# A change to a kernel

A Trainium2 kernel in Tile for eight cores. Each change is traced through the code before it is run; then its result is given, and at the end why.

## The inputs

From the reference program:

~~~python
kernel_name = 'mk_decoder_postln_d1_seqx_r8_2ad802'
~~~

The reference program's inputs, by name, type and shape, before any split over the cores:

~~~text
x: bfloat16 [32, 128, 128]
ctx_1024: bfloat16 [32, 77, 128]
L0_attn_Wq: bfloat16 [128, 128]
L0_attn_Wk: bfloat16 [128, 128]
L0_attn_Wv: bfloat16 [128, 128]
L0_attn_Wo: bfloat16 [128, 128]
L0_attn_delta: bfloat16 [128]
L0_attn_G1: bfloat16 [128, 64]
L0_attn_G2: bfloat16 [64, 128]
L0_attn_norm_w: bfloat16 [128]
L0_xattn_Wq: bfloat16 [128, 128]
L0_xattn_Wkv: bfloat16 [16, 128]
L0_xattn_Wc: bfloat16 [128, 128]
L0_ffn_router_w: bfloat16 [128, 16]
L0_ffn_router_b: bfloat16 [16]
L0_ffn_w1: bfloat16 [16, 128, 256]
L0_ffn_b1: bfloat16 [16, 256]
L0_ffn_w2: bfloat16 [16, 256, 128]
L0_ffn_b2: bfloat16 [16, 128]
~~~

## The kernel

This version passes the check below. Parts that the changes do not touch are left out, as marked.

~~~python
import numpy as np
import concourse.bass as bass
import concourse.tile as tile
from concourse import mybir
from contextlib import ExitStack
F32 = mybir.dt.float32
BF = mybir.dt.bfloat16
AF = mybir.ActivationFunctionType
OP = mybir.AluOpType
AX = mybir.AxisListType
PSUM = bass.MemoryType.PSUM
NB = 4
T = 128
D = 128
M = 77
NH = 16
E = 16
EPS = 1e-5
SHIFT = 43.668272375276551
def input_shard_spec():
    return {
        "x": (("core_a", "core_b", "hbm"), None, None),
        "ctx_1024": (("core_a", "core_b", "hbm"), None, None),
    }
class Chains:
    def __init__(self):
        self.free = {}
        self.events = {}
        self.pools = {}
        self.chains = []
    def add(self, gen, prio=0.0, t=0.0):
        c = {"g": gen, "p": prio, "r": t, "m": t, "h": None, "last": None}
        self.chains.append(c)
        self._step(c, None)
    def _step(self, c, val):
        while True:
            try:
                h = c["g"].send(val)
            except StopIteration:
                self.chains.remove(c)
                return
            val = None
            if h[0] == "set":
                self.events[h[1]] = c["m"]
            elif h[0] == "free":
                self.pools[h[1]].append((c["m"], h[2]))
            else:
                c["h"] = h
                return
    def run(self):
        while self.chains:
            best = None
            progress = False
            for c in list(self.chains):
                h = c["h"]
                if h[0] == "wait":
                    if all(e in self.events for e in h[1:]):
                        t = max(self.events[e] for e in h[1:]) + 150
                        c["r"] = max(c["r"], t)
                        c["m"] = max(c["m"], t)
                        progress = True
                        self._step(c, None)
                    continue
                if h[0] == "get":
                    continue
                opts, dep = h[1], h[2]
                for eng, dur in opts:
                    lat = 130 if eng == c["last"] else 190
                    r = max(c["r"], c["m"] + lat if dep else 0)
                    st = max(r, self.free.get(eng, 0))
                    key = (st + (dur if len(opts) > 1 else 0) + c["p"], c["p"])
                    if best is None or key < best[0]:
                        best = (key, c, eng, dur, st, r)
            if progress:
                continue
            got = False
            for c in sorted(self.chains, key=lambda c: c["p"]):
                h = c["h"]
                if h[0] == "get" and self.pools[h[1]]:
                    self.pools[h[1]].sort(key=lambda x: x[0])
                    t, tile_ = self.pools[h[1]].pop(0)
                    c["r"] = max(c["r"], t + 150)
                    c["m"] = max(c["m"], t)
                    self._step(c, tile_)
                    got = True
                    break
            if got:
                continue
            key, c, eng, dur, st, r = best
            self.free[eng] = st + dur
            c["r"] = r
            c["m"] = max(c["m"], st + dur)
            c["last"] = eng
            self._step(c, eng)
def op(eng, dur, dep=True):
    return ("op", ((eng, dur),), dep)
def alt(a, v, dep=True):
    return ("op", (("A", a), ("V", v)), dep)
def _consts():
    p = np.arange(128)
    tt = np.arange(64)
    m1 = -((p[:, None] % 64) <= tt[None, :]).astype(float)
    m2 = np.where(p[:, None] < 64, -1.0, -((p[:, None] - 64) <= tt[None, :]).astype(float))
    blk = ((p[:, None] // 64) == (p[None, :] // 64)) / 64.0
    hm4 = ((p[:, None] % 32) // 8 == np.arange(4)[None, :]).astype(float)
    rev = np.broadcast_to((77.0 - np.arange(77))[None, :], (128, 77))
    return np.concatenate([m1, m2, blk, hm4, rev], axis=1).astype(np.float32)
def kernel(tc, ins, outs):
    nc = tc.nc
    V, S, G, PE, SP = nc.vector, nc.scalar, nc.gpsimd, nc.tensor, nc.sync
    with ExitStack() as st:
        sb = st.enter_context(tc.tile_pool(name="sb", bufs=1))
        pp = st.enter_context(tc.tile_pool(name="pp", bufs=1, space=PSUM))
        st.enter_context(tc.manual_schedule())
        ch = Chains()
        ch.pools["a"] = [(0.0, pp.tile([128, 512], F32, name=f"one{i}")) for i in range(4)]
        ch.pools["b"] = [(0.0, pp.tile([128, 1024], F32, name=f"two{i}")) for i in range(2)]
        cnt = [0]
        def tmp(shape, dt=F32):
            cnt[0] += 1
            return sb.tile(list(shape), dt, name=f"t{cnt[0]}")
        def cp(eng, dst, src):
            if eng == "A":
                S.copy(dst, src)
            else:
                V.tensor_copy(dst, src)
        ident = sb.tile([128, 128], BF, name="ident")
        G.memset(ident[:], 0.0)
        G.affine_select(out=ident[:], in_=ident[:], compare_op=OP.not_equal, fill=1.0, base=0, pattern=[[-1, 128]], channel_multiplier=1)
        x_sb = sb.tile([T, NB, D], BF, name="x_sb")
        xin = ins["x"].rearrange("b t c -> t b c")
        SP.dma_start(out=x_sb[:, 0:2, :], in_=xin[:, 0:2, :])
        def load(name, shape, src=None, eng=SP, dt=BF):
            t = sb.tile(shape, dt, name="w_" + name)
            eng.dma_start(out=t[:], in_=ins[name][:, :] if src is None else src)
            return t
        Wk = load("L0_attn_Wk", [D, D], eng=S)
        S.preload_act_table_set("sigmoid_and_others")
        SP.dma_start(out=x_sb[:, 2:4, :], in_=xin[:, 2:4, :])
# ... lines 140 to 144 left out
        ctab = sb.tile([128, 64 + 64 + 128 + 4 + 77], BF, name="ctab")
        table = nc.inline_tensor(_consts(), name="ctable")
        G.dma_start(out=ctab[:], in_=table[:, :])
# ... lines 148 to 150 left out
        hm4b = ctab[:, 256:260]
        rev = ctab[:, 260:337]
        ctx = sb.tile([M, NB, D], BF, name="ctx")
        SP.dma_start(out=ctx[:], in_=ins["ctx_1024"].rearrange("b m c -> m b c"))
# ... lines 155 to 159 left out
        w1 = sb.tile([128, E, 256], BF, name="w1")
        SP.dma_start(out=w1[:], in_=ins["L0_ffn_w1"].rearrange("e h i -> h e i"))
        w1l = sb.tile([128, E, 256], BF, name="w1l")
        SP.dma_start(out=w1l[:], in_=ins["L0_ffn_w1"][:, 127, :].partition_broadcast(128))
        rw = load("L0_ffn_router_w", [128, E], eng=G, dt=F32)
        rb = load("L0_ffn_router_b", [128, E], ins["L0_ffn_router_b"][:].partition_broadcast(128), eng=G, dt=F32)
        w2 = sb.tile([128, E, 2, D], BF, name="w2")
        SP.dma_start(out=w2[:], in_=ins["L0_ffn_w2"].rearrange("e (p k) h -> p e k h", k=2))
        b2 = load("L0_ffn_b2", [E, D])
        SP.dma_start(out=w1[127:128].rearrange("p e i -> p (e i)"), in_=ins["L0_ffn_b1"].rearrange("e i -> (e i)").unsqueeze(0))
        identf = sb.tile([128, 128], F32, name="identf")
        G.memset(identf[:], 0.0)
        G.affine_select(out=identf[:], in_=identf[:], compare_op=OP.not_equal, fill=1.0, base=0, pattern=[[-1, 128]], channel_multiplier=1)
        epsc = sb.tile([128, 1], F32, name="epsc")
        V.memset(epsc[:], EPS)
        shc = sb.tile([128, 1], F32, name="shc")
        V.memset(shc[:], SHIFT)
        mhalf = sb.tile([128, 1], F32, name="mhalf")
        V.memset(mhalf[:], -0.5)
        ones = sb.tile([128, 1], BF, name="ones")
        V.memset(ones[:], 1.0)
        onef = sb.tile([128, 1], F32, name="onef")
        V.memset(onef[:], 1.0)
        flr = sb.tile([128, 64], F32, name="flr")
        V.memset(flr[:], 1e-37)
        hm4 = sb.tile([128, 4], F32, name="hm4")
        V.tensor_scalar(hm4[:], hm4b, float(8 ** -0.5), None, OP.mult)
        mvx = sb.tile([M, NB, 9], F32, name="mvx")
        V.memset(mvx[:], 1.0)
        xT = sb.tile([D, NB, T], BF, name="xT")
        f = sb.tile([128, NB, 2, 64], F32, name="f")
        P = sb.tile([128, NB, 2, 64], F32, name="P")
        R = sb.tile([128, NB, 2, 64], F32, name="R")
        sq_ = sb.tile([128, NB, T], F32, name="sigq")
        sg = sb.tile([128, NB, T], F32, name="sg")
        qs = sb.tile([128, NB, T], BF, name="qs")
        KS = sb.tile([128, NB, 3, 64], BF, name="KS")
        v = sb.tile([128, NB, D], BF, name="v")
        A = sb.tile([128, NB, 2, T], BF, name="A")
        G.memset(A[64:128, :, :, 0:64], 0.0)
        x2T = sb.tile([D, NB, T], BF, name="x2T")
        G.memset(x2T[:], 1.0)
        Won = sb.tile([128, D], BF, name="Won")
        x1 = sb.tile([T, NB, D], F32, name="x1")
        x1T = sb.tile([D, NB, T], BF, name="x1T")
        def fl2(ap):
            return ap.rearrange("p b t -> p (b t)")
        def fl3(ap):
            return ap.rearrange("p b c t -> p (b c t)")
        def r2(ap, n=128):
            return ap.rearrange("p (a b) -> p a b", b=n)
        def ln(src, dst):
            n = len(src)
            mv = tmp([128, n, 2])
            st6 = tmp([128, n, 6])
            for i in range(n):
                yield op("V", 200, i == 0)
                V.bn_stats(st6[:, i, :], src[i])
            for i in range(n):
                yield op("V", 75, i == 0)
                V.bn_aggr(mv[:, i, :], st6[:, i, :])
            ve = tmp([128, n])
            rs = tmp([128, n])
            yield op("G", 142)
            G.tensor_add(ve[:], mv[:, :, 1], epsc[:].to_broadcast([128, n]))
            yield op("G", 600)
            G.tensor_tensor(rs[:], ve[:], mhalf[:].to_broadcast([128, n]), OP.pow)
            for i in range(n):
                yield op("V", 260, i == 0)
                V.tensor_scalar(dst[i], src[i], mv[:, i, 0:1], rs[:, i:i + 1], OP.subtract, OP.mult)
        def c_x(h):
            bs = slice(2 * h, 2 * h + 2)
            ps = yield ("get", "a")
            for i in range(2):
                yield op("P", 107, i == 0)
                PE.matmul(ps[:, i * T:i * T + T], x_sb[:, 2 * h + i, :], ident[:], start=True, stop=True)
            e = yield alt(300, 200)
            cp(e, xT[:, bs, :], r2(ps[:, 0:256]))
            yield ("free", "a", ps)
            yield ("set", f"xT{h}")
        def c_f(h):
            bs = slice(2 * h, 2 * h + 2)
            yield ("wait", f"xT{h}")
            pz = yield ("get", "a")
            yield op("P", 213)
# ... lines 245 to 253 left out
            yield ("set", f"P{h}")
            yield ("wait", "tL")
            lnp = tmp([128, 256])
            yield op("A", 307)
# ... lines 258 to 264 left out
            V.tensor_mul(KS[:, bs, 1, :], KS[:, bs, 0, :], P[:, bs, 0, 63:64].to_broadcast([128, 2, 64]))
            yield ("wait", f"qs{h}")
            ap = yield ("get", "b")
            apv = ap[:].rearrange("p (h z) -> p h z", h=2)[:, :, 0:256].rearrange("p h (b t) -> p b h t", b=2)
# ... lines 269 to 281 left out
            yield ("free", "b", ap)
            yield ("wait", f"v{h}", f"sg{h}")
            ss = yield ("get", "a")
            for i in range(2):
# ... lines 286 to 314 left out
            yield ("set", f"x1{h}")
        def c_q(h):
            bs = slice(2 * h, 2 * h + 2)
            yield ("wait", f"xT{h}")
            pz = yield ("get", "a")
            yield op("P", 213)
            PE.matmul(pz[:, 0:256], Wq[:], fl2(xT[:, bs, :]), start=True, stop=True)
            yield op("A", 264)
            S.activation(fl2(sq_[:, bs]), pz[:, 0:256], AF.Sigmoid)
            yield ("set", f"s{h}q")
            qg = tmp([128, 256])
            yield op("V", 335)
            V.tensor_mul(qg[:], fl2(sq_[:, bs]), pz[:, 0:256])
            yield ("free", "a", pz)
            yield ("wait", f"P{h}")
            yield op("V", 335)
            V.tensor_mul(fl2(qs[:, bs]), qg[:], fl3(P[:, bs]))
            yield ("set", f"qs{h}")
        def c_g(h):
            bs = slice(2 * h, 2 * h + 2)
            yield ("wait", f"xT{h}")
            pz = yield ("get", "a")
            yield op("P", 213)
            PE.matmul(pz[0:64, 0:256], G1[:], fl2(xT[:, bs, :]), start=True, stop=True)
            hT = tmp([64, 256], BF)
            e = yield alt(300, 331)
            cp(e, hT[:], pz[0:64, 0:256])
            yield op("P", 213)
            PE.matmul(pz[:, 256:512], G2[:], hT[:], start=True, stop=True)
            yield op("A", 264)
            S.activation(fl2(sg[:, bs]), pz[:, 256:512], AF.Sigmoid)
            yield ("set", f"s{h}g")
            yield ("set", f"sg{h}")
            yield ("free", "a", pz)
        def c_v(h):
            bs = slice(2 * h, 2 * h + 2)
            yield ("wait", f"xT{h}")
            pz = yield ("get", "a")
            for i in range(2):
                yield op("P", 107, i == 0)
                PE.matmul(pz[:, i * T:i * T + T], xT[:, 2 * h + i, :], Wv[:], start=True, stop=True)
            e = yield alt(300, 331)
            cp(e, v[:, bs, :], r2(pz[:, 0:256]))
            yield ("free", "a", pz)
            yield ("set", f"v{h}")
        def c_table(events, name, table):
            yield ("wait",) + tuple(events)
            yield op("A", 1283)
            S.preload_act_table_set(table)
            yield ("set", name)
        def c_won():
            yield op("V", 160)
            V.tensor_scalar(Won[:], Wo[:], nw[:], None, OP.mult)
        cT = sb.tile([D, NB, M], BF, name="cT")
        cTf = cT[:].rearrange("p b m -> p (b m)")
        WqT = sb.tile([D, D], BF, name="WqT")
        WcT = sb.tile([D, D], BF, name="WcT")
        WkT = sb.tile([D, 16, 8], BF, name="WkT")
        WvT = sb.tile([D, 8], BF, name="WvT")
        Mx = sb.tile([D, NB, M], BF, name="Mx")
        KB = sb.tile([128, NB, 4, M], BF, name="KB")
        def c_ctx():
            ps = yield ("get", "a")
            p4 = r2(ps[:])
            yield op("P", 256)
            for b in range(NB):
                PE.matmul(p4[:, b, 0:M], ctx[:, b, :], ident[0:M, 0:M], start=True, stop=True)
            e = yield alt(360, 390)
            cp(e, cT[:], p4[:, :, 0:M])
            yield op("P", 220)
            PE.matmul(ps[:, 0:128], xWq[:], ident[:], start=True, stop=True)
            PE.matmul(ps[:, 128:256], xWc[:], ident[:], start=True, stop=True)
            PE.matmul(ps[:, 256:272], xWkv[:], ident[0:16, 0:16], start=True, stop=True)
            e = yield alt(160, 198)
            cp(e, WkT[:], ps[:, 256:264].unsqueeze(1).to_broadcast([128, 16, 8]))
            e = yield alt(58, 70, False)
            cp(e, WvT[:], ps[:, 264:272])
            e = yield alt(160, 198, False)
            cp(e, WqT[:], ps[:, 0:128])
            e = yield alt(160, 198, False)
            cp(e, WcT[:], ps[:, 128:256])
            yield op("P", 260)
            PE.matmul(ps[:, 0:NB * M], WkT[:].rearrange("p h k -> p (h k)"), cTf, start=True, stop=True)
            for k in range(4):
                e = yield alt(401, 420, k == 0)
                kp = ps[:, 0:NB * M].rearrange("p (b m) -> p b m", b=NB)
                if e == "A":
                    S.activation(KB[:, :, k, :], kp, AF.Copy, scale=hm4[:, k:k + 1])
                else:
                    V.tensor_scalar(KB[:, :, k, :], kp, hm4[:, k:k + 1], None, OP.mult)
            yield op("P", 260)
            PE.matmul(ps[:, 0:NB * M], xWq[:], cTf, start=True, stop=True)
            for b in range(NB):
                PE.matmul(ps[0:M, 320 + b * 8:328 + b * 8], cT[:, b, :], WvT[:], start=True, stop=True)
            e = yield alt(360, 390)
            cp(e, Mx[:].rearrange("p b m -> p (b m)"), ps[:, 0:NB * M])
            e = yield alt(80, 100, False)
            cp(e, mvx[:, :, 0:8], ps[0:M, 320:352].rearrange("p (b k) -> p b k", b=NB))
            yield ("free", "a", ps)
            yield ("set", "ctx")
        def c_fold():
            for k in range(8):
                yield op("G", 1105, False)
                s = slice(k * 512, (k + 1) * 512)
                a = w1[0:127].rearrange("p e i -> p (e i)")[:, s]
                G.tensor_sub(a, a, w1l[0:127].rearrange("p e i -> p (e i)")[:, s])
                yield ("set", f"w{k}")
        x2 = sb.tile([T, NB, D], F32, name="x2")
        x2Tf = sb.tile([D, NB, T], F32, name="x2Tf")
        good = sb.tile([128, NB, NH], F32, name="good")
        q_ = [tmp([128, T], BF) for b in range(NB)]
        oh_ = [tmp([128, M], BF) for b in range(NB)]
        PT_ = [tmp([M, 2, 8, T], BF) for b in range(NB)]
        def c_s2(b, safe=False):
            t = "z" if safe else ""
            if not safe:
                yield ("wait", f"x1{b // 2}", "ctx", "tL")
            qp = yield ("get", "a")
            yield op("P", 213)
            PE.transpose(qp[:, 0:T], x1[:, b, :], identf[:])
            e = yield alt(160, 198)
            cp(e, x1T[:, b, :], qp[:, 0:T])
            yield op("P", 107)
            PE.matmul(qp[:, T:2 * T], WqT[:], x1T[:, b, :], start=True, stop=True)
            yield op("P", 64, False)
            sc = qp[:, 2 * T:2 * T + M]
            PE.matmul(sc, x1T[:, b, :], Mx[:, b, :], start=True, stop=True)
            e = yield alt(160, 198)
            cp(e, q_[b][:], qp[:, T:2 * T])
            ch.add(c_arg(b, qp, t), b * 10.0)
            if safe:
                yield from softmax_safe(b)
            else:
                for hh in range(2):
                    lg = yield ("get", "b")
                    l8 = lg[0:M].rearrange("p (h t) -> p h t", h=8)
                    yield op("P", 430, hh == 0)
                    for k in range(4):
                        for g in range(2):
                            gs = slice(64 * hh + 32 * g, 64 * hh + 32 * g + 32)
                            PE.matmul(l8[:, 4 * g + k, :], KB[gs, b, k, :], q_[b][gs, :], start=True, stop=True)
                    yield op("A", 904)
                    S.activation(PT_[b][:, hh, :, :].rearrange("p h t -> p (h t)"), lg[0:M], AF.Exp)
                    yield ("free", "b", lg)
            yield ("set", f"e{t}{b}")
            yield ("wait", f"a{t}{b}")
            om = yield ("get", "a")
            yield op("P", 10)
            PE.matmul(om[0:M, 144:145], oh_[b][:], ones[:], start=True, stop=True)
            mvn = tmp([M, 9], BF)
            yield op("V", 78)
            V.tensor_tensor(mvn[:], mvx[:, b, :], om[0:M, 144:145].to_broadcast([M, 9]), OP.mult)
            yield op("P", 430)
            for h in range(NH):
                PE.matmul(om[:, h * 9:h * 9 + 9], PT_[b][:, h // 8, h % 8, :], mvn[:], start=True, stop=True)
            ov = om[:, 0:144].rearrange("p (h k) -> p h k", k=9)
            rec = tmp([128, NH])
            yield op("V", 165)
            V.reciprocal(rec[:], ov[:, :, 8])
            oo = tmp([128, NH, 8], BF)
            yield op("V", 202)
            V.tensor_tensor(oo[:], ov[:, :, 0:8], rec[:].unsqueeze(2).to_broadcast([128, NH, 8]), OP.mult)
            if not safe:
                ch.add(c_good(b, rec), b * 10.0)
            yield op("P", 107)
            PE.matmul(om[:, 160:288], oo[:].rearrange("p h k -> p (h k)"), ident[:], start=True, stop=True)
# ... lines 481 to 489 left out
            yield op("P", 213)
            PE.transpose(om[:, 0:T], x2[:, b, :], identf[:])
            e = yield alt(160, 198)
            cp(e, x2T[0:127, b, :], om[0:127, 0:T])
            yield ("set", f"x2{t}{b}")
            e = yield alt(160, 198, False)
            cp(e, x2Tf[:, b, :], om[:, 0:T])
            yield ("free", "a", om)
            yield ("set", f"x2f{t}{b}")
        def c_arg(b, qp, t):
            sc = qp[:, 2 * T:2 * T + M]
            smx, fst, hit = tmp([128, 1]), tmp([128, 1]), tmp([128, M])
            yield op("V", 145, False)
            V.reduce_max(smx[:], sc, axis=AX.X)
            yield op("V", 209)
            V.scalar_tensor_tensor(hit[:], sc, smx[:], rev, OP.is_equal, OP.mult)
            yield ("free", "a", qp)
            yield op("V", 149)
            V.reduce_max(fst[:], hit[:], axis=AX.X)
            yield op("V", 169)
            V.tensor_scalar(oh_[b][:], hit[:], fst[:], None, OP.is_equal)
            yield ("set", f"a{t}{b}")
        def c_good(b, rec):
            clp = tmp([128, NH])
            yield op("G", 150)
            G.tensor_scalar(clp[:], rec[:], 1e-30, 1e25, OP.max, OP.min)
            yield op("V", 85)
            V.tensor_tensor(good[:, b, :], clp[:], rec[:], OP.is_equal)
            yield ("set", f"ok{b}")
        def softmax_safe(b):
            yield ("wait", f"az{b}")
            np_ = yield ("get", "a")
            yield op("P", 64)
            PE.matmul(np_[:, 0:M], ones[:].to_broadcast([128, 128]), oh_[b][:], start=True, stop=True)
            neg = sb_safe["neg"]
            yield op("V", 169)
            V.tensor_scalar(neg[:], np_[:, 0:M], 0.0, -1e30, OP.is_equal, OP.mult)
            yield ("free", "a", np_)
            l4, mx8, e8 = sb_safe["l4"], sb_safe["mx8"], sb_safe["e8"]
            l8 = l4[:].rearrange("p g k m -> p (g k) m")
            for hh in range(2):
                lg = yield ("get", "b")
                for g in range(2):
                    gs = slice(64 * hh + 32 * g, 64 * hh + 32 * g + 32)
                    yield op("P", 300)
                    PE.matmul(lg[:, g * 512:g * 512 + 4 * M], q_[b][gs, :], KB[gs, b, :, :].rearrange("p k m -> p (k m)"), start=True, stop=True)
                for g in range(2):
                    yield op("V", 400)
                    V.tensor_tensor(l4[:, g], lg[:, g * 512:g * 512 + 4 * M].rearrange("p (k m) -> p k m", k=4), neg[:].unsqueeze(1).to_broadcast([128, 4, M]), OP.add)
                yield op("V", 700)
                V.reduce_max(mx8[:], l8, axis=AX.X)
                yield op("V", 700)
                V.tensor_tensor(l8, l8, mx8[:].unsqueeze(2).to_broadcast([128, 8, M]), OP.subtract)
                yield op("A", 700)
                S.activation(e8[:], l8, AF.Exp)
                yield op("P", 900)
                for h in range(8):
                    PE.matmul(lg[0:M, h * T:h * T + T], e8[:, h, :], ident[:], start=True, stop=True)
                yield op("V", 1000)
                V.tensor_copy(PT_[b][:, hh, :, :].rearrange("p h t -> p (h t)"), lg[0:M, :])
                yield ("free", "b", lg)
        sb_safe = {"neg": tmp([128, M]), "l4": tmp([128, 2, 4, M]), "mx8": tmp([128, 8]), "e8": tmp([128, 8, M], BF)}
        cw = sb.tile([128, NB, E], F32, name="cw")
        acc = sb.tile([T, NB, D], F32, name="acc")
        acc1 = sb.tile([T, NB, D], F32, name="acc1")
        y = sb.tile([T, NB, D], BF, name="y")
        def c_gates(h, safe=False):
            t = "z" if safe else ""
            bs = slice(2 * h, 2 * h + 2)
            yield ("wait", f"x2f{t}{2 * h}", f"x2f{t}{2 * h + 1}", "tG")
            gp = yield ("get", "a")
            rp = gp[:, 0:2 * E].rearrange("p (i e) -> p i e", i=2)
            yield op("P", 130)
            for i in range(2):
                PE.matmul(rp[:, i, :], x2Tf[:, 2 * h + i, :], rw[:], start=True, stop=True)
            rl = tmp([128, 2, E])
            yield op("V", 102)
            V.tensor_tensor(rl[:], rp, rb[:].unsqueeze(1).to_broadcast([128, 2, E]), OP.add)
            top = tmp([128, 2, 8])
            for i in range(2):
                yield op("V", 85, i == 0)
                V.max(top[:, i, :], rl[:, i, :])
            rsh = tmp([128, 2, E])
            yield op("V", 102)
            V.tensor_tensor(rsh[:], rl[:], top[:, :, 0:1].to_broadcast([128, 2, E]), OP.subtract)
            yield op("V", 20, False)
            V.memset(top[:, :, 4:8], -3e38)
            th = tmp([128, 2, E])
            yield op("A", 120)
            S.activation(th[:], rsh[:], AF.Tanh, scale=0.5)
            left = tmp([128, 2, E])
            for i in range(2):
                yield op("V", 85, False)
                V.match_replace(left[:, i, :], top[:, i, :], rl[:, i, :], 3e38)
            den = tmp([128, 2, E])
            yield op("V", 85)
            V.tensor_scalar(den[:], th[:], -1.0, 1.0, OP.mult, OP.add)
            yield op("V", 269)
            V.reciprocal(den[:], den[:])
            sel = tmp([128, 2, E])
            yield op("V", 102)
            V.scalar_tensor_tensor(sel[:], left[:], 3e38, den[:], OP.is_equal, OP.mult)
            ex = tmp([128, 2, E])
            yield op("V", 102)
            V.scalar_tensor_tensor(ex[:], th[:], 1.0, sel[:], OP.add, OP.mult)
            rsm = tmp([128, 2])
            yield op("V", 102)
            V.reduce_sum(rsm[:], ex[:], axis=AX.X)
            yield op("V", 81)
            V.reciprocal(rsm[:], rsm[:])
            yield op("V", 102)
            V.tensor_tensor(cw[:, bs], ex[:], rsm[:].unsqueeze(2).to_broadcast([128, 2, E]), OP.mult)
            yield op("P", 426)
            for i in range(2):
                PE.transpose(gp[0:E, 32 + i * T:32 + (i + 1) * T], cw[:, 2 * h + i, :], identf[:])
            cT16 = tmp([E, 2, T], BF)
            e = yield alt(300, 331)
            cp(e, cT16[:], r2(gp[0:E, 32:32 + 2 * T]))
            yield op("P", 214)
            for i in range(2):
                PE.matmul(gp[:, i * D:i * D + D], cT16[:, i, :], b2[:], start=True, stop=True)
            yield op("V", 335)
            V.tensor_add(acc[:, bs], x2[:, bs], r2(gp[:, 0:256]))
            yield ("free", "a", gp)
            yield ("set", f"acc{t}{h}")
        hm_ = [[tmp([128, 4, 2, T], BF) for q in range(4)] for b in range(NB)]
        def c_up(b, safe=False):
            t = "z" if safe else ""
            yield ("wait", f"x2{t}{b}", "tG")
            for q in range(4):
                yield ("wait", f"w{2 * q}", f"w{2 * q + 1}")
                hp = yield ("get", "b")
                for i in range(4):
                    yield op("P", 140, False)
                    for k in range(2):
                        PE.matmul(hp[:, (2 * i + k) * T:(2 * i + k + 1) * T], w1[:, 4 * q + i, k::2], x2T[:, b, :], start=True, stop=True)
                yield op("A", 904)
                S.activation(hm_[b][q][:].rearrange("p i k t -> p (i k t)"), hp[:], AF.Gelu)
                yield ("free", "b", hp)
                yield ("set", f"hm{t}{b}{q}")
        def c_down(b, safe=False):
            t = "z" if safe else ""
            for q in range(4):
                yield ("wait", f"hm{t}{b}{q}", f"acc{t}{b // 2}")
                yp = yield ("get", "a")
                for i in range(4):
                    yield op("P", 140, False)
                    for k in range(2):
                        PE.matmul(yp[:, i * D:(i + 1) * D], hm_[b][q][:, i, k, :], w2[:, 4 * q + i, k, :], start=(k == 0), stop=(k == 1))
                for i in range(4):
                    e = 4 * q + i
                    a = (acc if i % 2 == 0 else acc1)[:, b, :]
                    if e == 15:
                        yield op("V", 200)
                        V.tensor_add(acc1[:, b, :], acc1[:, b, :], acc[:, b, :])
                    yield op("V", 262, i == 0 or e == 15)
                    if e == 1:
                        V.tensor_scalar(a, yp[:, i * D:(i + 1) * D], cw[:, b, e:e + 1], None, OP.mult)
                    else:
                        V.scalar_tensor_tensor(a, yp[:, i * D:(i + 1) * D], cw[:, b, e:e + 1], a, OP.mult, OP.add)
                yield ("free", "a", yp)
            yield ("set", f"y{t}{b}")
        okf = sb.tile([1, 1], mybir.dt.int32, name="okf")
        gsum = sb.tile([128, 1], F32, name="gsum")
        def c_flag():
            yield ("wait",) + tuple(f"ok{b}" for b in range(NB))
            yield op("V", 140)
            V.reduce_sum(gsum[:], good[:].rearrange("p b h -> p (b h)"), axis=AX.X)
            fp = yield ("get", "a")
            yield op("P", 30)
            PE.matmul(fp[0:1, 0:1], gsum[:], onef[:], start=True, stop=True)
            yield op("V", 70)
            V.tensor_copy(okf[:], fp[0:1, 0:1])
            yield ("free", "a", fp)
        for h in range(2):
            t0 = 2600.0 + 700 * h
            ch.add(c_x(h), h * 5.0, t0)
            ch.add(c_f(h), h * 5.0, t0)
            ch.add(c_q(h), 10 + h * 5.0, t0)
            ch.add(c_g(h), 20 + h * 5.0, t0)
            ch.add(c_v(h), 30 + h * 5.0, t0)
        ch.add(c_table([f"s{h}{k}" for h in range(2) for k in "fqg"], "tL", "natural_log_exp_and_others"))
        ch.add(c_won(), 200.0, 8000.0)
        ch.add(c_ctx(), 100.0, 8000.0)
        ch.add(c_fold(), 500.0, 13500.0)
        for b in range(NB):
            ch.add(c_s2(b), b * 10.0)
        ch.add(c_table([f"e{b}" for b in range(NB)], "tG", "gelu_and_others"))
        ch.add(c_gates(0), 0.0)
        ch.add(c_gates(1), 20.0)
        ch.add(c_up(0), 50.0)
        ch.add(c_down(0), 60.0)
        ch.add(c_flag(), 40.0)
        ch.run()
        ok = nc.values_load(okf[:], min_val=0, max_val=128 * NB * NH)
        with tc.If(ok < 128 * NB * NH):
            S.preload_act_table_set("natural_log_exp_and_others")
            for b in range(NB):
                ch.add(c_s2(b, True))
                ch.run()
            S.preload_act_table_set("gelu_and_others")
            for c in (c_gates(0, True), c_gates(1, True), c_up(0, True), c_down(0, True)):
                ch.add(c)
            ch.run()
        every = [sb.tile([T, 8, D], BF, name=f"every{b}") for b in range(NB)]
        ov = outs[0].rearrange("(r b) t c -> b t r c", r=8)
        with tc.collective(replica_groups=[list(range(8))], shared_outs=[e[:] for e in every], sems=NB) as cc:
            def c_fin(b):
                yield ("wait", f"y{b}")
                yield from ln([acc1[:, b, :]], [y[:, b, :]])
                yield op("G", 1300)
                inc = cc.remote_dma_broadcast_einops(every[b][:], y[:, b, :], remote_sem=cc.sems[b], repeat="R p f -> S p R f")
                yield ("set", f"bc{b}")
                yield ("wait", f"bc{min(b + 1, NB - 1)}")
                yield op("G", 100)
                cc.wait_inc(cc.sems[b], inc, acquire=[every[b][:]])
                SP.dma_start(out=ov[b], in_=every[b][:])
            for b in range(NB):
                if b:
                    ch.add(c_up(b), 50.0 + 20 * b)
                    ch.add(c_down(b), 60.0 + 20 * b)
                ch.add(c_fin(b), 0.0)
            ch.run()
~~~

## The check

Each version is built for the chip and then run in the instruction-level simulator with its race detector on. The run must end, and the outputs must be finite and agree with the reference within bounds. A version can fail by a data race, a semaphore race, a deadlock, NaN or inf, wrong values, a read of memory that it has not written, or a refusal by the build. The simulator fills memory that was never written with NaN and refuses most reads of bytes that still belong to an earlier tile. Tile gives a tile its slot at its first write; tiles of one tag take their slots in the order in which the code first writes them, while other ready work may be reordered; a deadlock over slots is found when the kernel is built. The race detector takes semaphore waits and drains, with what follows from them, as order. Queue order serves between TensorE's matmuls and transposes, except in the row-tile case below; on another engine it does not order a compute instruction's write after an earlier compute instruction's read, whatever the distance. It also counts as data races, when nothing orders them, two engines on one PSUM bank and 32-partition quadrant, reads included; two matmuls from different row tiles of one tiling mode into one bank and quadrant; and two Pool instructions in which different Q7 cores both read or both write the same 16 partitions, the cores being counted from each operand's start partition. A wait on an engine's compute instruction covers its earlier compute instructions. Most reads of SBUF or PSUM bytes last written under another tensor's name are refused, padding included.

## Change 1, to the kernel above

~~~diff
--- before.py
+++ after.py
@@ -42,6 +42,8 @@
             val = None
             if h[0] == "set":
                 self.events[h[1]] = c["m"]
+            elif h[0] == "lat":
+                c["m"] += h[1]
             elif h[0] == "free":
                 self.pools[h[1]].append((c["m"], h[2]))
             else:
@@ -110,6 +112,7 @@
     V, S, G, PE, SP = nc.vector, nc.scalar, nc.gpsimd, nc.tensor, nc.sync
     with ExitStack() as st:
         sb = st.enter_context(tc.tile_pool(name="sb", bufs=1))
+        dr = st.enter_context(tc.tile_pool(name="dr", bufs=1, space=bass.MemoryType.DRAM))
         pp = st.enter_context(tc.tile_pool(name="pp", bufs=1, space=PSUM))
         st.enter_context(tc.manual_schedule())
         ch = Chains()
@@ -183,7 +186,6 @@
         flr = sb.tile([128, 64], F32, name="flr")
         V.memset(flr[:], 1e-37)
         hm4 = sb.tile([128, 4], F32, name="hm4")
-        V.tensor_scalar(hm4[:], hm4b, float(8 ** -0.5), None, OP.mult)
         mvx = sb.tile([M, NB, 9], F32, name="mvx")
         V.memset(mvx[:], 1.0)
         xT = sb.tile([D, NB, T], BF, name="xT")
@@ -218,12 +220,9 @@
             for i in range(n):
                 yield op("V", 75, i == 0)
                 V.bn_aggr(mv[:, i, :], st6[:, i, :])
-            ve = tmp([128, n])
             rs = tmp([128, n])
-            yield op("G", 142)
-            G.tensor_add(ve[:], mv[:, :, 1], epsc[:].to_broadcast([128, n]))
             yield op("G", 600)
-            G.tensor_tensor(rs[:], ve[:], mhalf[:].to_broadcast([128, n]), OP.pow)
+            G.scalar_tensor_tensor(rs[:], mv[:, :, 1], EPS, mhalf[:].to_broadcast([128, n]), OP.add, OP.pow)
             for i in range(n):
                 yield op("V", 260, i == 0)
                 V.tensor_scalar(dst[i], src[i], mv[:, i, 0:1], rs[:, i:i + 1], OP.subtract, OP.mult)
@@ -363,6 +362,9 @@
             S.preload_act_table_set(table)
             yield ("set", name)
         def c_won():
+            yield op("V", 71)
+            V.tensor_scalar(hm4[:], hm4b, float(8 ** -0.5), None, OP.mult)
+            yield ("set", "hm4")
             yield op("V", 160)
             V.tensor_scalar(Won[:], Wo[:], nw[:], None, OP.mult)
         cT = sb.tile([D, NB, M], BF, name="cT")
@@ -395,6 +397,7 @@
             cp(e, WcT[:], ps[:, 128:256])
             yield op("P", 260)
             PE.matmul(ps[:, 0:NB * M], WkT[:].rearrange("p h k -> p (h k)"), cTf, start=True, stop=True)
+            yield ("wait", "hm4")
             for k in range(4):
                 e = yield alt(401, 420, k == 0)
                 kp = ps[:, 0:NB * M].rearrange("p (b m) -> p b m", b=NB)
@@ -413,9 +416,9 @@
             yield ("free", "a", ps)
             yield ("set", "ctx")
         def c_fold():
-            for k in range(8):
-                yield op("G", 1105, False)
-                s = slice(k * 512, (k + 1) * 512)
+            for k in range(16):
+                yield op("G", 580, False)
+                s = slice(k * 256, (k + 1) * 256)
                 a = w1[0:127].rearrange("p e i -> p (e i)")[:, s]
                 G.tensor_sub(a, a, w1l[0:127].rearrange("p e i -> p (e i)")[:, s])
                 yield ("set", f"w{k}")
@@ -424,6 +427,7 @@
         good = sb.tile([128, NB, NH], F32, name="good")
         q_ = [tmp([128, T], BF) for b in range(NB)]
         oh_ = [tmp([128, M], BF) for b in range(NB)]
+        mvn_ = [tmp([M, 9], BF) for b in range(NB)]
         PT_ = [tmp([M, 2, 8, T], BF) for b in range(NB)]
         def c_s2(b, safe=False):
             t = "z" if safe else ""
@@ -441,32 +445,18 @@
             PE.matmul(sc, x1T[:, b, :], Mx[:, b, :], start=True, stop=True)
             e = yield alt(160, 198)
             cp(e, q_[b][:], qp[:, T:2 * T])
-            ch.add(c_arg(b, qp, t), b * 10.0)
+            ch.add(c_arg(b, qp, t), b * 150.0)
             if safe:
                 yield from softmax_safe(b)
             else:
-                for hh in range(2):
-                    lg = yield ("get", "b")
-                    l8 = lg[0:M].rearrange("p (h t) -> p h t", h=8)
-                    yield op("P", 430, hh == 0)
-                    for k in range(4):
-                        for g in range(2):
-                            gs = slice(64 * hh + 32 * g, 64 * hh + 32 * g + 32)
-                            PE.matmul(l8[:, 4 * g + k, :], KB[gs, b, k, :], q_[b][gs, :], start=True, stop=True)
-                    yield op("A", 904)
-                    S.activation(PT_[b][:, hh, :, :].rearrange("p h t -> p (h t)"), lg[0:M], AF.Exp)
-                    yield ("free", "b", lg)
-            yield ("set", f"e{t}{b}")
-            yield ("wait", f"a{t}{b}")
+                ch.add(c_exp(b), b * 150.0)
+            yield ("wait", f"a{t}{b}", f"e{t}{b}0")
             om = yield ("get", "a")
-            yield op("P", 10)
-            PE.matmul(om[0:M, 144:145], oh_[b][:], ones[:], start=True, stop=True)
-            mvn = tmp([M, 9], BF)
-            yield op("V", 78)
-            V.tensor_tensor(mvn[:], mvx[:, b, :], om[0:M, 144:145].to_broadcast([M, 9]), OP.mult)
-            yield op("P", 430)
-            for h in range(NH):
-                PE.matmul(om[:, h * 9:h * 9 + 9], PT_[b][:, h // 8, h % 8, :], mvn[:], start=True, stop=True)
+            for hh in range(2):
+                yield ("wait", f"e{t}{b}{hh}")
+                yield op("P", 215)
+                for h in range(8 * hh, 8 * hh + 8):
+                    PE.matmul(om[:, h * 9:h * 9 + 9], PT_[b][:, h // 8, h % 8, :], mvn_[b][:], start=True, stop=True)
             ov = om[:, 0:144].rearrange("p (h k) -> p h k", k=9)
             rec = tmp([128, NH])
             yield op("V", 165)
@@ -496,6 +486,19 @@
             cp(e, x2Tf[:, b, :], om[:, 0:T])
             yield ("free", "a", om)
             yield ("set", f"x2f{t}{b}")
+        def c_exp(b):
+            for hh in range(2):
+                lg = yield ("get", "b")
+                l8 = lg[0:M].rearrange("p (h t) -> p h t", h=8)
+                yield op("P", 430, hh == 0)
+                for k in range(4):
+                    for g in range(2):
+                        gs = slice(64 * hh + 32 * g, 64 * hh + 32 * g + 32)
+                        PE.matmul(l8[:, 4 * g + k, :], KB[gs, b, k, :], q_[b][gs, :], start=True, stop=True)
+                yield op("A", 904)
+                S.activation(PT_[b][:, hh, :, :].rearrange("p h t -> p (h t)"), lg[0:M], AF.Exp)
+                yield ("free", "b", lg)
+                yield ("set", f"e{b}{hh}")
         def c_arg(b, qp, t):
             sc = qp[:, 2 * T:2 * T + M]
             smx, fst, hit = tmp([128, 1]), tmp([128, 1]), tmp([128, M])
@@ -503,11 +506,15 @@
             V.reduce_max(smx[:], sc, axis=AX.X)
             yield op("V", 209)
             V.scalar_tensor_tensor(hit[:], sc, smx[:], rev, OP.is_equal, OP.mult)
-            yield ("free", "a", qp)
             yield op("V", 149)
             V.reduce_max(fst[:], hit[:], axis=AX.X)
             yield op("V", 169)
             V.tensor_scalar(oh_[b][:], hit[:], fst[:], None, OP.is_equal)
+            yield op("P", 10)
+            PE.matmul(qp[0:M, 400:401], oh_[b][:], ones[:], start=True, stop=True)
+            yield op("V", 78)
+            V.tensor_tensor(mvn_[b][:], mvx[:, b, :], qp[0:M, 400:401].to_broadcast([M, 9]), OP.mult)
+            yield ("free", "a", qp)
             yield ("set", f"a{t}{b}")
         def c_good(b, rec):
             clp = tmp([128, NH])
@@ -548,76 +555,75 @@
                 yield op("V", 1000)
                 V.tensor_copy(PT_[b][:, hh, :, :].rearrange("p h t -> p (h t)"), lg[0:M, :])
                 yield ("free", "b", lg)
+                yield ("set", f"ez{b}{hh}")
         sb_safe = {"neg": tmp([128, M]), "l4": tmp([128, 2, 4, M]), "mx8": tmp([128, 8]), "e8": tmp([128, 8, M], BF)}
-        cw = sb.tile([128, NB, E], F32, name="cw")
-        acc = sb.tile([T, NB, D], F32, name="acc")
-        acc1 = sb.tile([T, NB, D], F32, name="acc1")
         y = sb.tile([T, NB, D], BF, name="y")
-        def c_gates(h, safe=False):
+        cT_ = [tmp([E, T], BF) for b in range(NB)]
+        cwd = [dr.tile([E, T], BF, name=f"cwd{b}") for b in range(NB)]
+        cwb = [tmp([128, E, T], BF) for b in range(NB)]
+        def c_gates(b, safe=False):
             t = "z" if safe else ""
-            bs = slice(2 * h, 2 * h + 2)
-            yield ("wait", f"x2f{t}{2 * h}", f"x2f{t}{2 * h + 1}", "tG")
+            yield ("wait", f"x2f{t}{b}")
             gp = yield ("get", "a")
-            rp = gp[:, 0:2 * E].rearrange("p (i e) -> p i e", i=2)
-            yield op("P", 130)
-            for i in range(2):
-                PE.matmul(rp[:, i, :], x2Tf[:, 2 * h + i, :], rw[:], start=True, stop=True)
-            rl = tmp([128, 2, E])
-            yield op("V", 102)
-            V.tensor_tensor(rl[:], rp, rb[:].unsqueeze(1).to_broadcast([128, 2, E]), OP.add)
-            top = tmp([128, 2, 8])
-            for i in range(2):
-                yield op("V", 85, i == 0)
-                V.max(top[:, i, :], rl[:, i, :])
-            rsh = tmp([128, 2, E])
-            yield op("V", 102)
-            V.tensor_tensor(rsh[:], rl[:], top[:, :, 0:1].to_broadcast([128, 2, E]), OP.subtract)
+            yield op("P", 60)
+            PE.matmul(gp[:, 0:E], x2Tf[:, b, :], rw[:], start=True, stop=True)
+            rl = tmp([128, E])
+            yield op("V", 85)
+            V.tensor_tensor(rl[:], gp[:, 0:E], rb[:], OP.add)
+            top = tmp([128, 8])
+            yield op("V", 80)
+            V.max(top[:], rl[:])
+            rsh = tmp([128, E])
+            yield op("V", 85)
+            V.tensor_scalar(rsh[:], rl[:], top[:, 0:1], None, OP.subtract)
+            yield ("wait", "tG")
+            th = tmp([128, E])
+            yield op("A", 110)
+            S.activation(th[:], rsh[:], AF.Tanh, scale=0.5)
             yield op("V", 20, False)
-            V.memset(top[:, :, 4:8], -3e38)
-            th = tmp([128, 2, E])
-            yield op("A", 120)
-            S.activation(th[:], rsh[:], AF.Tanh, scale=0.5)
-            left = tmp([128, 2, E])
-            for i in range(2):
-                yield op("V", 85, False)
-                V.match_replace(left[:, i, :], top[:, i, :], rl[:, i, :], 3e38)
-            den = tmp([128, 2, E])
+            V.memset(top[:, 4:8], -3e38)
+            left = tmp([128, E])
+            yield op("V", 80, False)
+            V.match_replace(left[:], top[:], rl[:], 3e38)
+            den = tmp([128, E])
+            yield op("V", 75)
+            V.tensor_scalar(den[:], th[:], -1.0, 1.0, OP.mult, OP.add)
+            yield op("V", 165)
+            V.reciprocal(den[:], den[:])
+            sel = tmp([128, E])
             yield op("V", 85)
-            V.tensor_scalar(den[:], th[:], -1.0, 1.0, OP.mult, OP.add)
-            yield op("V", 269)
-            V.reciprocal(den[:], den[:])
-            sel = tmp([128, 2, E])
-            yield op("V", 102)
             V.scalar_tensor_tensor(sel[:], left[:], 3e38, den[:], OP.is_equal, OP.mult)
-            ex = tmp([128, 2, E])
-            yield op("V", 102)
+            ex = tmp([128, E])
+            yield op("V", 85)
             V.scalar_tensor_tensor(ex[:], th[:], 1.0, sel[:], OP.add, OP.mult)
-            rsm = tmp([128, 2])
-            yield op("V", 102)
+            rsm = tmp([128, 1])
+            yield op("V", 85)
             V.reduce_sum(rsm[:], ex[:], axis=AX.X)
-            yield op("V", 81)
+            yield op("V", 70)
             V.reciprocal(rsm[:], rsm[:])
-            yield op("V", 102)
-            V.tensor_tensor(cw[:, bs], ex[:], rsm[:].unsqueeze(2).to_broadcast([128, 2, E]), OP.mult)
-            yield op("P", 426)
-            for i in range(2):
-                PE.transpose(gp[0:E, 32 + i * T:32 + (i + 1) * T], cw[:, 2 * h + i, :], identf[:])
-            cT16 = tmp([E, 2, T], BF)
-            e = yield alt(300, 331)
-            cp(e, cT16[:], r2(gp[0:E, 32:32 + 2 * T]))
-            yield op("P", 214)
-            for i in range(2):
-                PE.matmul(gp[:, i * D:i * D + D], cT16[:, i, :], b2[:], start=True, stop=True)
-            yield op("V", 335)
-            V.tensor_add(acc[:, bs], x2[:, bs], r2(gp[:, 0:256]))
+            cw = tmp([128, E])
+            yield op("V", 85)
+            V.tensor_scalar(cw[:], ex[:], rsm[:], None, OP.mult)
+            yield op("P", 213)
+            PE.transpose(gp[0:E, 32:32 + T], cw[:], identf[:])
+            e = yield alt(160, 198)
+            cp(e, cT_[b][:], gp[0:E, 32:32 + T])
             yield ("free", "a", gp)
-            yield ("set", f"acc{t}{h}")
+            yield ("set", f"cT{t}{b}")
+            yield op("SP", 400)
+            SP.dma_start(out=cwd[b][:], in_=cT_[b][:])
+            yield ("lat", 1700)
+            yield op("SP", 400)
+            SP.dma_start(out=cwb[b][:].rearrange("p e t -> p (e t)"), in_=cwd[b][:].rearrange("e t -> (e t)").partition_broadcast(128))
+            yield ("lat", 3300)
+            yield ("set", f"cw{t}{b}")
         hm_ = [[tmp([128, 4, 2, T], BF) for q in range(4)] for b in range(NB)]
+        hs_ = [[tmp([128, 4, 2, T], BF) for q in range(4)] for b in range(NB)]
         def c_up(b, safe=False):
             t = "z" if safe else ""
             yield ("wait", f"x2{t}{b}", "tG")
             for q in range(4):
-                yield ("wait", f"w{2 * q}", f"w{2 * q + 1}")
+                yield ("wait", f"w{4 * q + 3}")
                 hp = yield ("get", "b")
                 for i in range(4):
                     yield op("P", 140, False)
@@ -627,28 +633,31 @@
                 S.activation(hm_[b][q][:].rearrange("p i k t -> p (i k t)"), hp[:], AF.Gelu)
                 yield ("free", "b", hp)
                 yield ("set", f"hm{t}{b}{q}")
-        def c_down(b, safe=False):
-            t = "z" if safe else ""
+        def c_scale(b):
+            yield ("wait", f"cw{b}")
             for q in range(4):
-                yield ("wait", f"hm{t}{b}{q}", f"acc{t}{b // 2}")
-                yp = yield ("get", "a")
+                yield ("wait", f"hm{b}{q}")
+                for i in ((0, 4),) if (b, q) != (NB - 1, 3) else ((0, 2), (2, 4)):
+                    yield op("V", 620 if i == (0, 4) else 330, False)
+                    V.tensor_tensor(hs_[b][q][:, i[0]:i[1]], hm_[b][q][:, i[0]:i[1]], cwb[b][:, 4 * q + i[0]:4 * q + i[1], :].unsqueeze(2).to_broadcast([128, i[1] - i[0], 2, T]), OP.mult)
+                    yield ("set", f"hs{b}{q}{i[0]}")
+        def c_down(b):
+            yield ("wait", f"cT{b}", f"hs{b}00")
+            yp = yield ("get", "a")
+            o = yp[:, 0:D]
+            yield op("P", 300)
+            PE.matmul(o, cT_[b][:], b2[:], start=True, stop=False)
+            PE.matmul(o, x2Tf[:, b, :], identf[:], start=False, stop=False)
+            for q in range(4):
                 for i in range(4):
+                    if i == 0 or (b, q, i) == (NB - 1, 3, 2):
+                        yield ("wait", f"hs{b}{q}{i}")
                     yield op("P", 140, False)
                     for k in range(2):
-                        PE.matmul(yp[:, i * D:(i + 1) * D], hm_[b][q][:, i, k, :], w2[:, 4 * q + i, k, :], start=(k == 0), stop=(k == 1))
-                for i in range(4):
-                    e = 4 * q + i
-                    a = (acc if i % 2 == 0 else acc1)[:, b, :]
-                    if e == 15:
-                        yield op("V", 200)
-                        V.tensor_add(acc1[:, b, :], acc1[:, b, :], acc[:, b, :])
-                    yield op("V", 262, i == 0 or e == 15)
-                    if e == 1:
-                        V.tensor_scalar(a, yp[:, i * D:(i + 1) * D], cw[:, b, e:e + 1], None, OP.mult)
-                    else:
-                        V.scalar_tensor_tensor(a, yp[:, i * D:(i + 1) * D], cw[:, b, e:e + 1], a, OP.mult, OP.add)
-                yield ("free", "a", yp)
-            yield ("set", f"y{t}{b}")
+                        PE.matmul(o, hs_[b][q][:, i, k, :], w2[:, 4 * q + i, k, :], start=False, stop=(q == 3 and i == 3 and k == 1))
+            yield from ln([o], [y[:, b, :]])
+            yield ("free", "a", yp)
+            yield ("set", f"y{b}")
         okf = sb.tile([1, 1], mybir.dt.int32, name="okf")
         gsum = sb.tile([128, 1], F32, name="gsum")
         def c_flag():
@@ -662,23 +671,22 @@
             V.tensor_copy(okf[:], fp[0:1, 0:1])
             yield ("free", "a", fp)
         for h in range(2):
-            t0 = 2600.0 + 700 * h
-            ch.add(c_x(h), h * 5.0, t0)
-            ch.add(c_f(h), h * 5.0, t0)
-            ch.add(c_q(h), 10 + h * 5.0, t0)
-            ch.add(c_g(h), 20 + h * 5.0, t0)
-            ch.add(c_v(h), 30 + h * 5.0, t0)
+            t0 = 2500.0 + 750 * h
+            ch.add(c_x(h), h * 50.0, t0)
+            ch.add(c_f(h), h * 50.0, t0)
+            ch.add(c_q(h), 200 + h * 50.0, t0)
+            ch.add(c_g(h), 100 + h * 50.0, t0)
+            ch.add(c_v(h), 600 + h * 50.0, t0)
         ch.add(c_table([f"s{h}{k}" for h in range(2) for k in "fqg"], "tL", "natural_log_exp_and_others"))
-        ch.add(c_won(), 200.0, 8000.0)
-        ch.add(c_ctx(), 100.0, 8000.0)
-        ch.add(c_fold(), 500.0, 13500.0)
+        ch.add(c_won(), 800.0, 6500.0)
+        ch.add(c_ctx(), 800.0, 6000.0)
+        ch.add(c_fold(), 300.0, 13500.0)
         for b in range(NB):
-            ch.add(c_s2(b), b * 10.0)
-        ch.add(c_table([f"e{b}" for b in range(NB)], "tG", "gelu_and_others"))
-        ch.add(c_gates(0), 0.0)
-        ch.add(c_gates(1), 20.0)
-        ch.add(c_up(0), 50.0)
-        ch.add(c_down(0), 60.0)
+            ch.add(c_s2(b), b * 150.0)
+        ch.add(c_table([f"e{b}1" for b in range(NB)], "tG", "gelu_and_others"))
+        for b in range(2):
+            ch.add(c_gates(b), 100.0 + 100 * b)
+            ch.add(c_up(b), 200.0 + 100 * b)
         ch.add(c_flag(), 40.0)
         ch.run()
         ok = nc.values_load(okf[:], min_val=0, max_val=128 * NB * NH)
@@ -688,15 +696,15 @@
                 ch.add(c_s2(b, True))
                 ch.run()
             S.preload_act_table_set("gelu_and_others")
-            for c in (c_gates(0, True), c_gates(1, True), c_up(0, True), c_down(0, True)):
-                ch.add(c)
+            for b in range(2):
+                ch.add(c_gates(b, True))
+                ch.add(c_up(b, True))
             ch.run()
         every = [sb.tile([T, 8, D], BF, name=f"every{b}") for b in range(NB)]
         ov = outs[0].rearrange("(r b) t c -> b t r c", r=8)
         with tc.collective(replica_groups=[list(range(8))], shared_outs=[e[:] for e in every], sems=NB) as cc:
             def c_fin(b):
                 yield ("wait", f"y{b}")
-                yield from ln([acc1[:, b, :]], [y[:, b, :]])
                 yield op("G", 1300)
                 inc = cc.remote_dma_broadcast_einops(every[b][:], y[:, b, :], remote_sem=cc.sems[b], repeat="R p f -> S p R f")
                 yield ("set", f"bc{b}")
@@ -705,8 +713,10 @@
                 cc.wait_inc(cc.sems[b], inc, acquire=[every[b][:]])
                 SP.dma_start(out=ov[b], in_=every[b][:])
             for b in range(NB):
-                if b:
-                    ch.add(c_up(b), 50.0 + 20 * b)
-                    ch.add(c_down(b), 60.0 + 20 * b)
+                if b >= 2:
+                    ch.add(c_gates(b), 100.0)
+                    ch.add(c_up(b), 200.0 + 100 * b)
+                ch.add(c_scale(b), 100.0 + 50 * b)
+                ch.add(c_down(b), 400.0 + 100 * b)
                 ch.add(c_fin(b), 0.0)
             ch.run()
~~~

### Trace

1. The hunks in order.
 - `Chains._step` gains `"lat"`, which adds to `c["m"]`.
 - DRAM pool `dr` is new.
 - The `hm4` write moves from setup into `c_won`, with event `hm4`, and `c_ctx` waits on it.
 - `ln` fuses add and pow into one `G.scalar_tensor_tensor`; tile `ve` goes.
 - `c_fold` makes 16 steps of 256 columns.
 - `mvn_` is allocated per batch. `c_s2` hands Exp to `c_exp`, and `c_arg` writes `qp[0:M, 400:401]` and `mvn_`.
 - `softmax_safe` sets `ez{b}{hh}`.
 - `c_gates` is per batch, with `cT_`, `cwd` (DRAM) and `cwb`; `cw`, `acc` and `acc1` go.
 - `hs_` and `c_scale` are new. `c_down` accumulates in one PSUM region and runs `ln` from it.
 - Priorities change, `c_up(1)` moves before the `If`, and the safe branch and collective chains are rewired.

2. `hm4`. Could `KB` read it before its write? `c_won` emits the `tensor_scalar` and then `("set", "hm4")`; `c_ctx` has `yield ("wait", "hm4")` before `for k in range(4)`. `c_won` needs only the V engine and no pool, so `c_ctx` can hold `ps` meanwhile without a cycle. `ctab` is filled at setup. The visible reads are thereby ordered in the program, and Tile adds the semaphore.

3. `ln`. Operands are `mv[:, :, 1]` as [128, n], the immediate `EPS`, and `mhalf` broadcast to [128, n]; the result is (var + EPS) pow -0.5, the same value as before. The tile operands are all in SBUF, as GpSimd requires, and every start partition is 0, so each Q7 core keeps its own 16 partitions. The old add-then-pow neighbours become one instruction. Whether the builder takes this form on Pool is not shown; the Trainium skill does not say. It stays a residual risk.

4. `c_fold`. w1 viewed as 16 × 256 = 4096 columns: k=0 is columns 0:256 (expert 0), k=7 is 1792:2048, k=15 is 3840:4096. `c_up` for q uses experts 4q to 4q+3 and waits `w{4 * q + 3}`: q=0 on w3, q=3 on w15. One chain emits k in order, so all four are emitted. Row 127, holding the bias, stays outside `0:127`. Closed.

5. `c_arg` on `qp`. Bank columns: 0:128 transpose, 128:256 q, 256:333 scores, 400 count. Does the new matmul at 400 disturb anything? `start=True` clears bits, not data, and no group accumulates in that bank. It reads `oh_`, which follows both score reads on V. The `q_` copy may be on ScalarE reading 128:256 of the same bank; Tile's bank-level tracking serialises a same-bank pair of two engines, as it does for the V score reads beside that copy. `qp` is freed only after `mvn_` is written. `a{b}` is set afterwards, so `mvn_[b]` is written before `om` matmuls read it. The `tensor_tensor` has a single PSUM input. Closed.

6. `c_exp`. It is added after `cp(e, q_[b][:], ...)` has been emitted, and `ctx` and `tL` were awaited by `c_s2`, so q, `KB` and the Exp table precede it. Row groups: g=0 writes `l8` 0 to 3 (bank 0 of the pair, 4×128 = 512 columns) and g=1 writes 4 to 7 (bank 1). Within one half, different row tiles stay in different banks. `om` halves wait `e{b}0` and `e{b}1`; heads 0–7 read `PT_[:,0]`, 8–15 read `PT_[:,1]`. `tG` waits all `e{b}1`, so no Exp follows the gelu preload.

7. Safe branch. `c_s2` waits `az{b}` and `ez{b}0`; `softmax_safe` sets `ez{b}0` and `ez{b}1` inside the same generator before that wait, and `c_arg(b, qp, "z")` sets `az{b}`. `c_gates(b, True)` waits `x2fz{b}`; `c_up(b, True)` waits `x2z{b}`. Both for b = 0, 1, which are exactly the batches computed before the `If`. Batches 2 and 3 run gates and up after it, on the rewritten `x2T`/`x2Tf`. `c_scale` and `c_down` come after for all four, so no stale product survives.

8. Pool "a", four tiles. Could chains starve? `c_gates` holds `gp` across `wait tG`. Before the `If` only gates 0 and 1 exist, so two tiles remain. `tG` needs `e3` events, hence `c_s2(2)` and `c_s2(3)` to get `qp`; `c_arg` frees it with no further `get`. A holder of `om` waits for `e{b}1`, which uses pool "b" only, and then proceeds in the printed lines without another `get`. (Lines 481–489 are left out.) In the collective, `c_down(b)` takes `yp` only after `cT{b}`, when that `gp` has been freed; four holders at most, and then no gate still needs one. `c_scale` and `c_up` need V and pool "b". Closed.

9. Gate broadcast. `gp[0:16, 32:160]` is copied to `cT_[b]` [16,128], sent to `cwd[b]`, then `cwb[b]` [128, 2048] reads `cwd[b]` as (e t). Does anything order the second DMA? A DMA that reads what an earlier DMA on the same queue writes is not ordered by the queue; the Trainium skill requires the first one's completion semaphore. `cwd` is a tile from a Tile pool, so Tile records the RAW dependency and emits that wait. `"lat"` only feeds the time model. The safe rewrite of `cT_` and `cwd` is a tracked WAR in the same way, and that of `cwb` a tracked WAW. Element (p, e, t) is cw[t, e], as needed.

10. `c_scale`. `hm_[b][q]` is [128,4,2,128]; `cwb[:, 4q:4q+4, :]` unsqueezed to [128,4,2,128] has three free dims, which a three-3-D-pattern instruction carries. Trips: (0,0) one piece 0:4; (3,3) pieces 0:2 and 2:4, setting `hs330` and `hs332`. `c_down` waits `hs{b}{q}0`, plus `hs332` at i=2. Names match.

11. `c_down`. Start on K=16 `cT_`×`b2`, then fp32 `x2Tf`×`identf` giving x2[t, d], then 32 bf16 matmuls; stop at q=3, i=3, k=1. Does K=16 beside K=128 count as a row-tile conflict? Both begin at row 0, and the larger one is not another row tile of the same mode, so TensorE order serves. `yp` is one bank held by one chain, so no other `start=True` clears its bits. `ln` reads PSUM on V after the final matmul; `G` touches only `mv`, `mhalf` and `rs`. Sum equals x2 + cw·b2 + Σ cw·(gelu·w2): the old result, with the gate rounded to bf16, small against a bf16 output.

12. Gates arithmetic. `rsh` uses `top[:, 0:1]` before the memset of 4:8; th lies in [-1, 0], so `1 - th` is at least 1. (1+th)/(1-th) is exp(rsh). No zero division.

13. Collective. `y{b}` is set after `ln`; each core sends b before waiting for b, in one identical program order. SP output DMAs standing ahead of later gate DMAs wait only on sends already ahead of them. Space: `hs_` adds 32 KiB and `cwb` 16 KiB per partition; `acc` and `acc1` return 4 KiB. Visible big tiles (w1, w1l, w2 24; `hm_` 32; `PT_` 16; `every` 8 KiB) leave ample room below 208 KiB, though the omitted tiles prevent an exact total.

14. Weighing. No fault was followed to a failure. The riskiest new access is `cwb` reading `cwd` through DRAM, closed by `cwd = [dr.tile(...)]`, whose dependency Tile tracks. The fused Pool instruction and the left-out lines are the remaining doubt. The forecast is a pass.

Verdict before the run: it passes the check (chance of passing: 80 in 100).

### Result

The version was refused by the build.

~~~text
ValueError: I-411: Engine Pool is invalid for TensorScalarPtr instruction. Must be DVE. A scalar_tensor_tensor runs only on the Vector engine (DVE), and the compiler refuses the program. Use nc.vector.scalar_tensor_tensor
~~~

## Trying a fix

Step 3 left this fault open. I-411's Pool `TensorScalarPtr` is the fused `G.scalar_tensor_tensor` in `ln`, which DVE alone may run. A repair can use add and `pow` in forms Pool already built: the earlier `ve` pair. No other printed `scalar_tensor_tensor` is on `G`.

~~~diff
--- before.py
+++ after.py
@@ -221,7 +221,10 @@
                 yield op("V", 75, i == 0)
                 V.bn_aggr(mv[:, i, :], st6[:, i, :])
+            ve = tmp([128, n])
             rs = tmp([128, n])
+            yield op("G", 142)
+            G.tensor_add(ve[:], mv[:, :, 1], epsc[:].to_broadcast([128, n]))
             yield op("G", 600)
-            G.scalar_tensor_tensor(rs[:], mv[:, :, 1], EPS, mhalf[:].to_broadcast([128, n]), OP.add, OP.pow)
+            G.tensor_tensor(rs[:], ve[:], mhalf[:].to_broadcast([128, n]), OP.pow)
             for i in range(n):
                 yield op("V", 260, i == 0)
~~~

Both restored Pool instructions passed in the kernel before the change, and `epsc` and `mhalf` are still set up, so I-411 should go. `ve` holds 4n bytes per partition for each call, which is negligible. The build stopped early, so a second fault may be hidden in the DRAM round trip through `cwd`, the mixed accumulation in `c_down` or the left-out lines. These leave moderate doubt; a pass is likelier. Chance of passing: 77 in 100.

The patched version passed the check.

The run confirms that the restored `G.tensor_add` and `G.tensor_tensor` build and that the patched version passes; it was not run on a chip. The patch cures the fault for the check by removing the refused call. It gives up only the fusion in `ln`, at the price of the tile `ve` and one more Pool instruction per call. The pass is for the whole version, so no other hunk was tested alone. The printed code shows no further place to mend.

## Why change 1 failed

The rule that decides the case comes from the message: a `scalar_tensor_tensor` runs only on the Vector engine. Operand shapes, memory and arithmetic play no part, since no operand can make the fused form acceptable on Pool. Before the change the lines were safe because `ln` used two plain Pool calls, while the printed `scalar_tensor_tensor` calls, such as those in `c_arg` and `c_gates`, were issued on `V`.

On a chip. The build refuses this version, so no program exists and nothing reaches a chip.

The trace in hindsight. Step 3 stopped short. It took up the right call and checked memory, start partitions and value, then left the builder's acceptance as "a residual risk". The wrong judgement is in step 14: it named the `cwb` read of `cwd` as the riskiest new access, kept the fused Pool instruction only as part of "the remaining doubt" and forecast a pass. Operands that suit Pool do not show that the instruction exists on that engine.

The printed kernel gave a sign but no proof: every printed `scalar_tensor_tensor` before the change is on `V`, while `ln` on `G` used `G.tensor_add` and `G.tensor_tensor`. The engine rule itself appears first in the message.

Step 11 names only the rounding of the gate, but `hs_` is `BF` too, so each scaled product is rounded as well; the result does not turn on this. Steps 4 and 9 hold: the fold events cover the experts that `c_up` reads, and the two DMAs through `cwd` passed in the patched version.

To carry over. When a change puts an instruction on an engine that has not run it before, by fusing two instructions or otherwise, check that the engine accepts it before checking its operands; by the message any `scalar_tensor_tensor` runs only on the Vector engine.
